# A change to a kernel

A Trainium2 kernel in raw Bass. Each change is traced through the code before it is run; then its result is given, and at the end why.

## The inputs

From the reference program:

~~~python
kernel_name = 'mk_xattn_ffn_d1_seqx_r2_a49de9'
~~~

The reference program's inputs, by name, type and shape:

~~~text
x: float32 [2, 2048, 512]
ctx_768: float32 [2, 77, 384]
L0_xattn_Wq: float32 [512, 512]
L0_xattn_Wk: float32 [384, 512]
L0_xattn_Wv: float32 [384, 512]
L0_xattn_Wo: float32 [512, 512]
L0_xattn_bo: float32 [512]
L0_ffn_gate_w: float32 [8, 512]
L0_ffn_w1: float32 [8, 512, 2048]
L0_ffn_w2: float32 [8, 2048, 512]
~~~

## The kernel

This version passes the check below. Parts that the changes do not touch are left out, as marked.

~~~python
import concourse.bass as bass
from concourse import mybir
from concourse.alu_op_type import AluOpType as ALU
from contextlib import ExitStack
import math
F32 = mybir.dt.float32
# ... lines 7 to 12 stand in the diff
B, S, D = 2, 2048, 512
H, HD = 8, 64
J, CK = 77, 384
E, F = 8, 2048
CAP = 2 * S // E
KD, KC, KF = D // P, CK // P, F // P
# ... lines 19 to 29 left out
CT = CAP // P
# ... lines 31 to 35 left out
SC, OC = HALF + GC, D // 2 + GC
def xattn_expert_choice(nc, x, ctx, wq, wk, wv, wo, bo, gate_w, w1, w2, out):
    xn2_rows = nc.dram_tensor("xn2_rows", (B * S, D), F32, kind="Internal").ap()
    x_blk = x.rearrange("b (n t p) d -> (b n) p t d", t=TPB, p=P)
    out_blk = out.rearrange("b (n t p) d -> (b n) p t d", t=TPB, p=P)
    out_rows = out.rearrange("b s d -> (b s) d")
    xn2_blk = xn2_rows.rearrange("(n t p) d -> n p t d", t=TPB, p=P)
# ... lines 43 to 49 stand in the diff
            fixed_at[0] += -(-math.prod(shape[1:]) * SIZE[dt] // 32) * 32
            return nc.alloc_sbuf_tensor_at(name, shape, dt, offset=off)
        ARENA = SB_END - 176128
        def put(name, off, shape, dt=F32):
            assert ARENA + off + math.prod(shape[1:]) * SIZE[dt] <= SB_END
            return nc.alloc_sbuf_tensor_at(name, shape, dt, offset=ARENA + off)
        def lookup(name, shape, dt=F32):
            off = lookup_at[0]
            lookup_at[0] += -(-math.prod(shape[1:]) * SIZE[dt] // 32) * 32
            assert lookup_at[0] <= 26624
            return put(name, off, shape, dt)
        def sem(name):
            return top.enter_context(nc.semaphore(name))
        ident = fixed("ident", [P, P])
# ... lines 64 to 87 left out
        tok_idx = fixed("tok_idx", [P, COLS, CT], U32)
        tok_gate = fixed("tok_gate", [P, COLS, CT])
        XB = put("XB", 135168, [P, 2, TPB, D])
        XN = put("XN", 151552, [P, TPB, D])
# ... lines 92 to 115 left out
        ps = top.enter_context(nc.psum_tensor("ps", [P, 8, 512], F32))
# ... lines 117 to 132 left out
        G, GF = 4, KF // 4
        w_at = fixed_at[0]
        w1_raw = fixed("w1_raw", [P, 2, KD, GF * P])
        w2_raw = fixed("w2_raw", [P, 2, GF, D])
# ... lines 137 to 156 left out
        c_ident = sem("c_ident")
        c_zero = sem("c_zero")
        c_const = sem("c_const")
        CONSTS = 16
        c_vx = sem("c_vx")
        d_ctx, d_gw, d_wk, d_wv, d_wq, d_wo, d_bo = (sem(f"d_{n}") for n in "ctx gw wk wv wq wo bo".split())
        p_ctxT = sem("p_ctxT")
        e_ctxT = sem("e_ctxT")
        p_kv = sem("p_kv")
        e_kv = sem("e_kv")
        p_wqT = sem("p_wqT")
        e_wqT = [sem(f"e_wqT{i}") for i in range(2)]
        p_fold = sem("p_fold")
        e_vxh, e_vxl, e_woh, e_wol, e_boh, e_bol = (sem(f"e_{n}") for n in "vxh vxl woh wol boh bol".split())
        e_hi = sem("e_hi")
        e_lo = sem("e_lo")
# ... lines 173 to 186 left out
        d_x = [sem(f"d_x{i}") for i in range(2)]
        d_xr = [sem(f"d_xr{i}") for i in range(2)]
        d_x1 = [sem(f"d_x1{i}") for i in range(2)]
        d_xn2 = [sem(f"d_xn2{i}") for i in range(2)]
        (v_st1, v_mv1, g_ve1, g_rs1, g_nb1, a_xn, p_xT, a_xTh, v_xTl, p_s, v_nmax, a_exp, v_rec, g_prob,
         p_tails, p_pT, a_tails, v_tails, a_pTh, v_pTl, p_o, v_x1, v_lg, g_nm2, a_sq2, g_var2, g_ve2, g_rs2, g_nb2, a_xn2, g_ring,
         g_sd, v_gmax, v_gsub, a_gexp, v_grec, v_gate) = (sem(n) for n in (
# ... lines 194 to 196 left out
        g_bo, e_gsum, e_gmean, e_gcen, e_gbo, e_gdiag, p_gwT, e_gwT, e_gw, e_gwl, p_woT, e_woT, p_wog = (
            sem(n) for n in ("g_bo e_gsum e_gmean e_gcen e_gbo e_gdiag p_gwT e_gwT e_gw e_gwl p_woT e_woT "
# ... lines 199 to 203 left out
        def sp_setup(sp):
# ... lines 205 to 214 left out
            for h in range(2):
                sp.dma_start(bo_m[0:1, h * OC:h * OC + D // 2],
                             bo[h * (D // 2):(h + 1) * (D // 2)].unsqueeze(0)).then_inc(d_bo, 16)
            sp.dma_start(XB[:, 1], x_blk[1]).then_inc(d_x[1], 16)
        def pool_setup(pool):
            pool.memset(ident[:], 0.0).then_inc(c_zero, 1)
# ... lines 221 to 232 left out
            pool.memset(over_d[:], 1.0 / D).then_inc(c_const, 1)
            pool.memset(minus_over_d[:], -1.0 / D).then_inc(c_const, 1)
# ... lines 235 to 344 left out
        def act_fold(act, n):
            act.wait_ge(p_fold, n + 1)
            src, hi, _ = fold_bufs(n)
            nc.scalar.activation(hi, src, ACT.Copy).then_inc(e_hi, 1)
        def dve_fold(dve, n):
            dve.wait_ge(e_hi, n + 1)
            src, hi, lo = fold_bufs(n)
            nc.vector.tensor_tensor(lo, src, hi.bitcast(F32), ALU.subtract).then_inc(e_lo, 1)
# ... lines 353 to 362 left out
        def act_setup(act):
            act.dma_start(gw_sb[:], gate_w).then_inc(d_gw, 16)
            act.dma_start(bo_b, bo.unsqueeze(0).broadcast_to([E, D])).then_inc(d_gw, 16)
            def wqT_even(t):
                act.wait_ge(p_wqT, t + 1)
                nc.scalar.activation(wqT[:, t, :], ps[:, WQ_BANKS[t], :], ACT.Copy).then_inc(e_wqT[0], 1)
            wqT_even(0)
            wqT_even(2)
            for n in range(NA):
                act_fold(act, n)
                if n == 0:
                    act.wait_ge(e_gwT, 1)
                    for b in range(B):
                        nc.scalar.activation(gate_cols(AH, b), gate_w_cols(), ACT.Copy).then_inc(e_gw, 1)
# ... lines 377 to 398 left out
        def dve_setup(dve):
# ... lines 400 to 440 left out
            for n in range(NA):
# ... lines 442 to 445 left out
                if n == 1:
                    dve.wait_ge(e_gw, B)
                    for b in range(B):
                        nc.vector.tensor_tensor(gate_cols(AL, b), gate_w_cols(), gate_cols(AH, b).bitcast(F32),
                                                ALU.subtract).then_inc(e_gwl, 1)
# ... lines 451 to 454 left out
                if n >= 5:
                    for m in range(2 * KD * (n - 5) // 3, 2 * KD * (n - 4) // 3):
# ... lines 457 to 459 left out
                        nc.vector.tensor_tensor(to, src, hi.bitcast(F32), ALU.subtract).then_inc(e_vxl, 1)
# ... lines 461 to 464 left out
        XR = put("XR", 143360, [P, 2, TPB, D])
        rows_in = [t[:].rearrange("p b t d -> p (b t) d") for t in (XB, XR)]
# ... lines 467 to 504 left out
        (s_init, s_bits, s_cand, s_hit, s_cnt, s_tot, s_kept, s_thr, s_link, s_mask, s_before, s_placed,
         s_vals, h_hot, h_used, h_found, h_fsum, h_idx) = (sem(n) for n in (
# ... lines 507 to 549 left out
        def dve_round(dve, b, k):
# ... lines 551 to 565 left out
            nc.vector.tensor_tensor(u32(cand), each_cand(threshold(b, k).bitcast(U32)), u32(bits), ALU.bitwise_or).then_inc(s_cand, 1)
# ... lines 567 to 658 left out
        def dve_found(dve, m, bank):
# ... lines 660 to 667 left out
            nc.vector.tensor_tensor(flat_gate[:, bass.ds(c * CT, CT)], fsum[:], found[:, 4, :],
                                    ALU.add).then_inc(h_idx, 1)
        PLAIN = (0, 1, E, E + 1)
        NPE = len(PLAIN) // B
        LOOKUPS = PLAIN + tuple(b * E + e for e in range(NPE, E) for b in range(B))
        f_raw = [sem(f"f_raw{i}") for i in range(2)]
        (f_w1h, f_w2h, f_w1l, f_w2l, f_up, f_gelu, f_hh, f_h, f_down, f_out, f_tr, f_eTh, f_eTl, f_ya, f_yd, f_rows,
         f_scat) = (sem(f"f_{n}") for n in
# ... lines 676 to 682 left out
        def sp_weights(sp, gg):
            e, g = PLAIN[gg // G] % E, gg % G
            if gg >= 2:
                sp.wait_ge(f_w2l, GF * (gg - 1))
            sp.dma_start(w1_raw[:, gg % 2], group_w1(e, g)).then_inc(f_raw[gg % 2], 16)
            sp.dma_start(w2_raw[:, gg % 2], group_w2(e, g)).then_inc(f_raw[gg % 2], 16)
        def sp_attention(sp):
# ... lines 690 to 713 left out
            for i in range(NBLK - 4, LAST + 1):
                step(i, i % 2, lambda n: 0 <= n < NBLK)
                if i == NBLK - 4:
                    for gg in range(2):
                        sp_weights(sp, gg)
# ... lines 719 to 753 left out
        def pool_gather(pool, i, qs=range(CT)):
            c = PLAIN[i]
            if 0 in qs:
                pool.wait_ge(h_idx, i + 1)
            if i == 0 and 0 in qs:
                pool.wait_ge(a_xn, NBLK)
# ... lines 760 to 766 stand in the diff
                                        in_offset=bass.IndirectOffsetOnAxis(ap=tok_idx[:, c, q:q + 1], axis=0),
                                        ).then_inc(f_rows, 16)
        def pool_attention(pool):
            def step(i, u, half, has):
# ... lines 771 to 811 left out
        def act_xTh(act, n):
            act.wait_ge(p_xT, n + 1)
            nc.scalar.activation(xTh[:], x_banks(n), ACT.Copy).then_inc(a_xTh, 1)
        def act_attention(act):
# ... lines 816 to 828 left out
            def step(i, u, half, has):
                if has(i - 1):
                    pTh, _ = probs_at(i)
                    act.wait_ge(p_tails, i)
                    nc.scalar.activation(pTh[0:TAIL, :, NCH - 1, :], tails, ACT.Copy).then_inc(a_tails, 1)
                    act.wait_ge(p_pT, i)
                    for tiles in transposed_parts(i):
                        nc.scalar.activation(pTh[:, tiles, 0:NCH - 1, :], transposed_at(tiles),
                                             ACT.Copy).then_inc(a_pTh, 1)
# ... lines 838 to 876 left out
        def dve_gate_scores(dve, n):
# ... lines 878 to 880 left out
            nc.vector.tensor_tensor(gsub[:], glog[:], gmax[:].unsqueeze(2).broadcast_to([P, TPB, E]),
                                    ALU.subtract).then_inc(v_gsub, 1)
# ... lines 883 to 908 left out
        def dve_xTl(dve, n):
            dve.wait_ge(a_xTh, n + 1)
            nc.vector.tensor_tensor(xTl[:], x_banks(n), xTh[:].bitcast(F32), ALU.subtract).then_inc(v_xTl, 1)
        def dve_wo_low(dve, c):
            dve.wait_ge(e_woh, c + 1)
            nc.vector.tensor_tensor(main_cols(wol, c), main_cols(wo_sb, c), main_cols(woh, c).bitcast(F32),
                                    ALU.subtract).then_inc(e_wol, 1)
        def dve_attention(dve):
# ... lines 917 to 924 left out
            def step(i, u, half, has):
# ... lines 926 to 928 left out
                if has(i - 1):
                    dve.wait_ge(a_tails, i)
                    nc.vector.tensor_tensor(pTl[0:TAIL, :, NCH - 1, :], tails,
                                            pTh[0:TAIL, :, NCH - 1, :].bitcast(F32),
                                            ALU.subtract).then_inc(v_tails, 1)
# ... lines 934 to 937 left out
                if has(i - 1):
                    for m, tiles in enumerate(transposed_parts(i)):
                        dve.wait_ge(a_pTh, i + m)
                        nc.vector.tensor_tensor(pTl[:, tiles, 0:NCH - 1, :], transposed_at(tiles),
                                                pTh[:, tiles, 0:NCH - 1, :].bitcast(F32),
                                                ALU.subtract).then_inc(v_pTl, 1)
# ... lines 944 to 958 left out
                if at(i, 0):
# ... lines 960 to 962 left out
                    nc.vector.tensor_tensor(bo_l[:], bo_m[:], bo_h[:].bitcast(F32), ALU.subtract).then_inc(e_bol, 1)
# ... lines 964 to 980 left out
                if at(i, FIRST):
                    dve.wait_ge(e_woh, KD + 1)
                    nc.vector.tensor_tensor(wo_gate_cols(wol), wo_gate_sums(), wo_gate_cols(woh).bitcast(F32),
                                            ALU.subtract).then_inc(e_wol, 1)
# ... lines 985 to 1171 left out
        first_w1h, first_w1l, first_w2h, first_w2l = (
            [put(f"{name}_{n}", 43008 + 4096 * m + 2048 * n, shape, F32R) for n in range(2)]
            for m, (name, shape) in enumerate((("first_w1h", [P, KD, P]), ("first_w1l", [P, KD, P]),
                                               ("first_w2h", [P, D]), ("first_w2l", [P, D]))))
# ... lines 1176 to 1179 left out
        eTh = [put(f"eTh{i}", (26624, 118784)[i], [P, KD, CAP], F32R) for i in range(2)]
        eTl = [put(f"eTl{i}", (34816, 126976)[i], [P, KD, CAP], F32R) for i in range(2)]
        hf = put("hf", 151552, [P, 2, CAP])
        hh = put("hh", 155648, [P, S3, CAP], F32R)
        hl = put("hl", 161792, [P, S3, CAP], F32R)
        Y = put("Y", 167936, [P, CT, D])
        NS = E - NPE
        NG = NS * G
        NPR = 7
        Th = put("Th", 0, [P, NPR, 2, CAP], F32R)
        Tl = put("Tl", 28672, [P, NPR, 2, CAP], F32R)
        Tf = put("Tf", 28672, [P, NPR, 2, CAP])
        Wh = put("Wh", 57344, [P, NPR, 2, 2, P], F32R)
        Wl = put("Wl", 71680, [P, NPR, 2, 2, P], F32R)
        Wf = put("Wf", 71680, [P, NPR, 2, 2, P])
        v2h = put("v2h", 86016, [P, GF, D], F32R)
        v2l = put("v2l", 94208, [P, GF, D], F32R)
        hhS = put("hhS", 102400, [P, B, GF, CAP], F32R)
        hlS = put("hlS", 118784, [P, B, GF, CAP], F32R)
        hfS = put("hfS", 118784, [P, B, GF, CAP])
        YS = put("YS", 159744, [P, B * CT, D])
        u2 = put("u2", 151552, [P, 2, CAP])
        u1 = put("u1", 155648, [P, CAP])
        u7 = put("u7", 157696, [P, CAP])
        A11, A12, SS2, SS3, SS1, A22, SS4 = range(NPR)
        B11, B21, TT2, TT3, TT1, TT4, B22 = range(NPR)
# ... lines 1206 to 1208 left out
        PRODUCTS = ((A11, 0), (A12, 0), (A11, 1), (A12, 1), (SS2, 0), (SS3, 0), (SS2, 1), (SS1, 0), (SS3, 1),
                    (SS1, 1), (A22, 0), (SS4, 0), (A22, 1), (SS4, 1))
        NU = len(PRODUCTS)
        HIDDEN = ((0, 0), (0, 2), (1, 1), (1, 3), (0, 1), (1, 0), (0, 3), (1, 2))
        W_ORDER = (A11, A12, A22, SS1, SS2, SS4, SS3)
        W_SUMS = {SS1: 1, SS2: 2, SS4: 3, SS3: 4}
        W_SUMS_READ = {SS1: 2, SS2: 3, SS4: 3, SS3: 4}
        D_BANKS = (2, 3, 0)
# ... lines 1217 to 1229 stand in the diff
            raw = w1_raw[:, n % 2].rearrange("p k (q two f) -> p k q two f", two=2, f=P)
            return raw[:, k:k + 2, :, half, :]
        SECOND_AT = (8, 12)
        ROUNDS_AT = tuple(range(3, KF))
        CHOICE_AT = KF + 2
        def rounds_in(n):
            if n not in ROUNDS_AT:
                return None, None
            k = n - ROUNDS_AT[0] + sum(q < n for q in SECOND_AT)
# ... lines 1239 to 1245 stand in the diff
        HOT_AT = {1: 4, **{m: HOTS[m - 2] for m in range(2, len(LOOKUPS))}}
        FOUND_AT = {1: 6, **{m: q + 1 for m, q in HOT_AT.items() if m > 1}}
        hot_of = {q: m for m, q in HOT_AT.items()}
# ... lines 1249 to 1261 stand in the diff
                    sp.wait_ge(s_Wl, NPR * (n - 2) + 3)
                    sp.wait_ge(s_sum, 4 * (n - 1))
# ... lines 1264 to 1269 stand in the diff
            def scatter(i):
                c = PLAIN[i]
                if i:
                    pool.wait_ge(f_scat, i * CT * 16)
# ... lines 1274 to 1279 left out
                                            out_offset=bass.IndirectOffsetOnAxis(ap=tok_idx[:, c, q:q + 1], axis=0),
                                            in_=Y[:, q, :], in_offset=None, compute_op=ALU.add,
                                            ).then_inc(f_scat, 16)
            def gather_pair(x, b):
# ... lines 1284 to 1292 stand in the diff
                                            ).then_inc(s_rows, 16)
            def scatter_pair(x, j):
                c, q = j // CT * E + NPE + x, j % CT
                if j == 0 and x:
                    pool.wait_ge(s_scat, 16 * ND * x)
                elif j == 0:
                    pool.wait_ge(f_scat, 16 * CT * len(PLAIN))
                pool.wait_ge(s_ev, ND * (x * G + G - 1) + j + 1)
                pool.indirect_dma_start(out=out_rows,
                                        out_offset=bass.IndirectOffsetOnAxis(ap=tok_idx[:, c, q:q + 1], axis=0),
                                        in_=YS[:, j, :], in_offset=None, compute_op=ALU.add,
                                        ).then_inc(s_scat, 16)
            def t_low(x, j):
                for m, idx in enumerate(T_SUMS):
                    pool.wait_ge(s_Th, 4 * (2 * x + j) + m + 1)
                    pool.tensor_tensor(Tl[:, idx, j], Tf[:, idx, j], Th[:, idx, j].bitcast(F32),
                                       ALU.subtract).then_inc(s_Tl, 1)
            pool_mean2(pool, NBLK - 1)
            pool_rstd2(pool, NBLK - 1)
            for u in range(2):
                pool.wait_ge(d_xn2[u], 16 * NBLK // 2)
                pool.wait_ge(d_x1[u], 16 * NBLK // 2)
            for i in range(len(PLAIN) - 1):
# ... lines 1316 to 1323 stand in the diff
            for n in range(NG):
                x, g = divmod(n, G)
                if g == 0 and x + 1 < NS:
                    gather_pair(x + 1, 0)
                    gather_pair(x + 1, 1)
                if g == G - 1:
                    for j in range(ND):
                        scatter_pair(x, j)
                        if x + 1 < NS and j in (3, 5):
                            t_low(x + 1, j // 2 - 1)
        def act_weights(act, n):
            gg, j = divmod(n, GF)
            if j == 0:
                act.wait_ge(f_raw[gg % 2], 32 * (gg // 2 + 1))
            if n >= 2 + S1:
                act.wait_ge(f_up, n - S1 + 1)
            nc.scalar.activation(w1_at(n)[0], w1_raw[:, gg % 2, :, j * P:(j + 1) * P], ACT.Copy).then_inc(f_w1h, 1)
            if n >= 2 + S2:
                act.wait_ge(f_down, n - S2 + 1)
            nc.scalar.activation(w2_at(n)[0], w2_raw[:, gg % 2, j, :], ACT.Copy).then_inc(f_w2h, 1)
        def dve_weights(dve, n):
            gg, j = divmod(n, GF)
            dve.wait_ge(f_w1h, n + 1)
            nc.vector.tensor_tensor(w1_at(n)[1], w1_raw[:, gg % 2, :, j * P:(j + 1) * P],
                                    w1_at(n)[0].bitcast(F32), ALU.subtract).then_inc(f_w1l, 1)
            dve.wait_ge(f_w2h, n + 1)
# ... lines 1350 to 1357 stand in the diff
                                    ALU.subtract).then_inc(f_eTl, 1)
        def pe_token_chunk(pe, i, k, bank):
            if k == 0:
                pe.wait_ge(f_rows, 16 * CT * (i + 1))
            if bank == 6:
                pe.wait_ge(f_eTl, i * KD + k)
            for c in range(CT):
                last = nc.tensor.transpose(ps[:, bank, c * P:(c + 1) * P],
                                           rows_in[0][:, c, k * P:(k + 1) * P], ident[:])
            last.then_inc(f_tr, 1)
        def act_experts(act):
            def slot(n):
# ... lines 1370 to 1379 left out
                if n == 2:
                    act_gate_exp(act, NBLK - 1)
                    act_normalise(act, X1[:, u], rs2, nb2, XN2[:, u], g_nb2, a_xn2, NBLK - 1)
# ... lines 1383 to 1390 stand in the diff
                    for idx in W_ORDER[0:3]:
                        w_high(0, idx)
                if n == T_AT[3] + 2:
                    t_high(0, 1)
                    for idx in W_ORDER[3:5]:
                        w_high(0, idx)
# ... lines 1397 to 1411 stand in the diff
                    nc.scalar.activation(Th[:, idx, j], Tf[:, idx, j], ACT.Copy).then_inc(s_Th, 1)
            def w_high(n, idx):
                if idx == W_ORDER[0]:
                    act.wait_ge(s_raw1[n % 2], 16 * (n // 2 + 1))
                    if n:
                        act.wait_ge(s_prod, NU * n)
                if idx in W_SUMS:
                    act.wait_ge(s_sum, 4 * n + W_SUMS[idx])
                    src = Wf[:, idx]
                else:
                    src = w_block(n, idx)
                nc.scalar.activation(Wh[:, idx], src, ACT.Copy).then_inc(s_Wh, 1)
            def w2_high(n, fs):
                if fs[0] == 0:
                    act.wait_ge(s_raw2[n % 2], 16 * (n // 2 + 1))
                    if n:
                        act.wait_ge(s_dn, ND * n)
                    else:
                        act.wait_ge(f_down, NPL)
                for f in fs:
                    nc.scalar.activation(v2h[:, f], w2_raw[:, n % 2, f, :], ACT.Copy).then_inc(s_v2h, 1)
            def hidden(n, m):
                b, f = HIDDEN[m]
                q = f // 2
                if (b, f % 2) == (0, 0):
                    act.wait_ge(s_c11, 2 * n + q + 1)
                    src = hfS[:, b, f]
                elif (b, f % 2) == (1, 1):
                    act.wait_ge(s_c22, 2 * n + q + 1)
                    src = hfS[:, b, f]
                elif (b, f % 2) == (0, 1):
                    act.wait_ge(s_c21, 2 * n + q + 1)
                    src = hfS[:, b, f]
                else:
                    act.wait_ge(s_prod, NU * n + 12 + 2 * q)
                    src = ps[:, ALPHA[q], :]
                nc.scalar.activation(hhS[:, b, f], src, ACT.Gelu)
                nc.scalar.activation(hfS[:, b, f], src, ACT.Gelu).then_inc(s_gelu, 1)
            def keep_u2(n, q):
                act.wait_ge(s_prod, NU * n + 5 + 2 * q)
                nc.scalar.activation(u2[:, q], ps[:, ALPHA[q], :], ACT.Copy).then_inc(s_u2, 1)
            def keep_u1(n, q):
                act.wait_ge(s_prod, NU * n + 1 + 2 * q)
                act.wait_ge(s_c11, 2 * n + q)
                nc.scalar.activation(u1[:], ps[:, ALPHA[q], :], ACT.Copy).then_inc(s_u1, 1)
            def keep_u7(n, q):
                act.wait_ge(s_prod, NU * n + 6 + 3 * q)
                act.wait_ge(s_c22, 2 * n + q)
                nc.scalar.activation(u7[:], ps[:, GAMMA[q], :], ACT.Copy).then_inc(s_u7, 1)
            def group(n):
                x, g = divmod(n, G)
# ... lines 1463 to 1471 left out
                keep_u2(n, 1)
                hidden(n, 2)
                keep_u7(n, 1)
# ... lines 1475 to 1491 stand in the diff
                slot(n)
                if n % KF == KF - 1:
                    i = n // KF
                    if i:
                        act.wait_ge(f_scat, 16 * CT * i)
                    for c in range(CT // 2, CT):
# ... lines 1498 to 1501 left out
                        nc.scalar.activation(Y[:, c, :], ps[:, c, :], ACT.Copy,
                                             scale=tok_gate[:, PLAIN[i], c:c + 1]).then_inc(f_ya, 1)
            for n in range(NG):
                group(n)
        def dve_experts(dve):
            def slot(n):
# ... lines 1508 to 1515 left out
                dve.wait_ge(f_hh, n + 1)
                nc.vector.tensor_tensor(hl[:, n % S3], hf[:, n % 2, :], hh[:, n % S3].bitcast(F32),
                                        ALU.subtract).then_inc(f_h, 1)
# ... lines 1519 to 1526 stand in the diff
                    dve_one_hot(hot_of[n])
                if n == 2:
                    dve_vals(0, E // 2, E - 2)
                if n == KF + 1:
# ... lines 1531 to 1546 left out
                if n == T_AT[3]:
                    for idx in (SS1, SS2, SS4, SS3):
                        w_sum(0, idx)
                if n == T_AT[3] + 2:
                    for idx in W_ORDER[0:3]:
                        w_low(0, idx)
# ... lines 1553 to 1571 stand in the diff
                a11, a12, a21, a22 = (w_block(n, i) for i in (A11, A12, -1, A22))
                if idx == SS1:
                    dve.wait_ge(s_raw1[n % 2], 16 * (n // 2 + 1))
                    if n:
                        dve.wait_ge(s_prod, NU * n)
                    one, two, op = a21, a22, ALU.add
                elif idx == SS2:
                    dve.wait_ge(s_sum, 4 * n + 1)
                    one, two, op = Wf[:, SS1], a11, ALU.subtract
                elif idx == SS4:
                    dve.wait_ge(s_sum, 4 * n + 2)
                    one, two, op = a12, Wf[:, SS2], ALU.subtract
                else:
                    one, two, op = a11, a21, ALU.subtract
                nc.vector.tensor_tensor(Wf[:, idx], one, two, op).then_inc(s_sum, 1)
            def w_low(n, idx):
                dve.wait_ge(s_Wh, NPR * n + W_ORDER.index(idx) + 1)
                if idx in W_SUMS:
                    dve.wait_ge(s_sum, 4 * n + W_SUMS_READ[idx])
# ... lines 1591 to 1593 left out
                nc.vector.tensor_tensor(Wl[:, idx], src, Wh[:, idx].bitcast(F32), ALU.subtract).then_inc(s_Wl, 1)
            def w2_low(n, fs):
                for f in fs:
                    dve.wait_ge(s_v2h, GF * n + f + 1)
                    nc.vector.tensor_tensor(v2l[:, f], w2_raw[:, n % 2, f, :], v2h[:, f].bitcast(F32),
                                            ALU.subtract).then_inc(s_v2l, 1)
            def c11(n, q):
                dve.wait_ge(s_prod, NU * n + 2 + 2 * q)
                dve.wait_ge(s_u1, 2 * n + q + 1)
                nc.vector.tensor_tensor(hfS[:, 0, 2 * q], ps[:, BETA[q], :], u1[:], ALU.add).then_inc(s_c11, 1)
            def c22(n, q):
                dve.wait_ge(s_prod, NU * n + 8 + 2 * q)
                dve.wait_ge(s_u7, 2 * n + q + 1)
                nc.vector.tensor_tensor(hfS[:, 1, 2 * q + 1], ps[:, ALPHA[q], :], u7[:], ALU.add).then_inc(s_c22, 1)
            def c21(n, q):
                dve.wait_ge(s_prod, NU * n + 11 + 2 * q)
                dve.wait_ge(s_u2, 2 * n + q + 1)
                nc.vector.tensor_tensor(hfS[:, 0, 2 * q + 1], ps[:, GAMMA[q], :], u2[:, q],
                                        ALU.add).then_inc(s_c21, 1)
            def low(n, m):
                b, f = HIDDEN[m]
                dve.wait_ge(s_gelu, ND * n + m + 1)
                nc.vector.tensor_tensor(hlS[:, b, f], hfS[:, b, f], hhS[:, b, f].bitcast(F32),
                                        ALU.subtract).then_inc(s_hid, 1)
            def evict(n, j):
# ... lines 1619 to 1621 left out
                dve.wait_ge(s_dn, ND * n + j + 1)
                if g == 0:
                    if j == 0 and x:
                        dve.wait_ge(s_scat, 16 * ND * x)
                    elif j == 0:
                        dve.wait_ge(f_scat, 16 * CT * len(PLAIN))
                    nc.vector.tensor_scalar(YS[:, j], src, gate, None, ALU.mult).then_inc(s_ev, 1)
                else:
                    if j == 0:
                        dve.wait_ge(s_ev, ND * n)
                    nc.vector.scalar_tensor_tensor(out=YS[:, j], in0=src, scalar=gate, in1=YS[:, j],
                                                   op0=ALU.mult, op1=ALU.add).then_inc(s_ev, 1)
            def group(n):
                x, g = divmod(n, G)
                more, last = n + 1 < NG, g == G - 1 and x + 1 < NS
                c11(n, 0)
                c11(n, 1)
# ... lines 1639 to 1642 left out
                c22(n, 0)
                low(n, 2)
                c22(n, 1)
                c21(n, 0)
                low(n, 3)
                low(n, 4)
                c21(n, 1)
# ... lines 1650 to 1658 left out
                    w_low(n + 1, A11)
                evict(n, 0)
                evict(n, 1)
                if more:
# ... lines 1663 to 1681 stand in the diff
                slot(n)
                if n % KF == KF - 1:
                    i = n // KF
                    if i:
                        dve.wait_ge(f_scat, 16 * CT * i)
                    for c in range(CT // 2):
                        dve.wait_ge(f_out, i * (CT - 1) + c + 1)
                        nc.vector.tensor_scalar(Y[:, c, :], ps[:, c, :], tok_gate[:, PLAIN[i], c:c + 1],
# ... lines 1690 to 1692 left out
        def pe_experts(pe):
            def up(n):
                i, f = divmod(n, KF)
# ... lines 1696 to 1700 left out
                for k in range(KD):
                    if f == 0:
                        pe.wait_ge(f_eTl, i * KD + k + 1)
                    th, tl = eTh[i % 2][:, k, :], eTl[i % 2][:, k, :]
# ... lines 1705 to 1709 left out
            def down(n):
                f = n % KF
                pe.wait_ge(f_h, n + 1)
                pe.wait_ge(f_w2l, n + 1)
                for c in range(CT):
# ... lines 1715 to 1718 left out
                    last = nc.tensor.matmul(ps[:, c, :], tl, wh, start=False, stop=(f == KF - 1))
                    if f == KF - 1 and c < CT - 1:
                        last.then_inc(f_out, 1)
                last.then_inc(f_down, 1)
            def slot(n):
# ... lines 1724 to 1732 left out
                    pe_before(pe, 1, 1)
                if n % KF >= 2:
                    down(n - 2)
                if rounds_in(n)[0] is not None:
# ... lines 1737 to 1766 stand in the diff
                bank = CHAIN[idx][q]
                if q == 0:
                    pe.wait_ge(s_Wl, NPR * n + W_ORDER.index(idx) + 1)
                if g == 0 and q == 0:
                    if idx == B11:
                        pe.wait_ge(s_Td, 4 * x + 3)
                    elif idx == B21:
                        pe.wait_ge(s_Td, 4 * x + 4)
                    elif idx in T_SUMS:
                        pe.wait_ge(s_Tl, 8 * x + 5 + T_SUMS.index(idx))
                if idx == A11:
                    if n:
                        pe.wait_ge(s_gelu, ND * (n - 1) + 6 + 2 * q)
                    elif q == 0:
                        pe.wait_ge(f_gelu, NPL)
                if idx == A12 and q == 1:
                    if n:
                        pe.wait_ge(s_ev, ND * (n - 1) + 6)
                    else:
                        pe.wait_ge(f_yd, CT // 2 * len(PLAIN) - 1)
                if idx == SS3 and q == 1 and n == 0:
                    pe.wait_ge(f_yd, CT // 2 * len(PLAIN))
                if idx == SS2:
                    pe.wait_ge(s_u1, 2 * n + q + 1)
                if idx == SS1:
                    pe.wait_ge(s_u2, 2 * n + q + 1)
                if idx == A22:
                    pe.wait_ge(s_u7, 2 * n + q + 1)
                if idx == SS4:
                    pe.wait_ge(s_c22, 2 * n + q + 1)
                go_on = dict(skip_group_check=idx not in OPENS)
                for k in range(2):
                    wh, wl = Wh[:, idx, k, q, :], Wl[:, idx, k, q, :]
                    th, tl = Th[:, idx, k, :], Tl[:, idx, k, :]
# ... lines 1801 to 1803 left out
                last.then_inc(s_prod, 1)
            def down_chunk(n, j, t):
                b, c = divmod(j, CT)
                f = F_ORDER[b][t]
                bank = D_BANKS[j % 3]
                if t == 0:
                    if j < 2 and n:
                        pe.wait_ge(s_ev, ND * (n - 1) + 7 + j)
                    elif j < 2:
                        pe.wait_ge(f_ya, CT // 2 * len(PLAIN) - 1 + j)
                    elif j >= 3:
                        pe.wait_ge(s_ev, ND * n + j - 2)
                if c == 0:
                    pe.wait_ge(s_hid, ND * n + HIDDEN.index((b, f)) + 1)
                if j == 0:
                    pe.wait_ge(s_v2l, GF * n + f + 1)
                wh, wl = v2h[:, f], v2l[:, f]
# ... lines 1821 to 1823 left out
                last = nc.tensor.matmul(ps[:, bank, :], tl, wh, start=False, stop=(t == GF - 1))
                if t == GF - 1:
                    last.then_inc(s_dn, 1)
            def group(n):
                x, g = divmod(n, G)
                for m in range(NU):
                    product(n, m)
                for j in range(2):
                    for t in range(GF - 1):
                        down_chunk(n, j, t)
# ... lines 1834 to 1841 stand in the diff
                slot(n)
            for n in range(NG):
                group(n)
        with nc.Block() as block:
# ... lines 1846 to 1887 left out
~~~

## The check

Each version is built for the chip and then run in the instruction-level simulator with its race detector on. The run must end, and the outputs must be finite and agree with the reference within bounds. A version can fail by a data race, a semaphore race, a deadlock, NaN or inf, wrong values, a read of memory that it has not written, or a refusal by the build. The simulator fills memory that was never written with NaN and refuses most reads of bytes that still belong to an earlier tile. The race detector takes semaphore waits and drains, with what follows from them, as order. Queue order serves between TensorE's matmuls and transposes, except in the row-tile case below; on another engine it does not order a compute instruction's write after an earlier compute instruction's read, whatever the distance. It also counts as data races, when nothing orders them, two engines on one PSUM bank and 32-partition quadrant, reads included; two matmuls from different row tiles of one tiling mode into one bank and quadrant; and two Pool instructions in which different Q7 cores both read or both write the same 16 partitions, the cores being counted from each operand's start partition. A wait on an engine's compute instruction covers its earlier compute instructions. Most reads of SBUF or PSUM bytes last written under another tensor's name are refused, padding included.

## Change 1, to the kernel above

~~~diff
--- before.py
+++ after.py
@@ -7,6 +7,7 @@
 F32R = mybir.dt.float32r
 BF16 = mybir.dt.bfloat16
 U32 = mybir.dt.uint32
+U16 = mybir.dt.uint16
 ACT = mybir.ActivationFunctionType
 AX = mybir.AxisListType
 P = 128
@@ -43,7 +44,7 @@
     top = ExitStack()
     with top:
         SB_BASE, SB_END = 16512, 229344
-        SIZE = {F32: 4, F32R: 4, U32: 4, BF16: 2}
+        SIZE = {F32: 4, F32R: 4, U32: 4, BF16: 2, U16: 2}
         fixed_at, lookup_at = [SB_BASE], [0]
         def fixed(name, shape, dt=F32):
             off = fixed_at[0]
@@ -760,7 +761,7 @@
                 for u in range(2):
                     pool.wait_ge(d_xn2[u], 16 * NBLK // B // 2)
             elif i:
-                pool.wait_ge(f_tr, i * KD)
+                pool.wait_ge(f_eTl, i * KD)
             src = xn2_rows[0:S, :] if i == 0 else xn2_rows
             for q in qs:
                 pool.indirect_dma_start(out=rows_in[0][:, q, :], out_offset=None, in_=src,
@@ -1217,13 +1218,51 @@
         ND = B * CT
         F_ORDER = ((0, 2, 1, 3), (1, 3, 0, 2))
         T_SUMS = (TT2, TT3, TT1, TT4)
-        T_BANKS = ((5, 6), (7, 1))
-        T_AT = (54, 56, 58, 60)
+        T_AT = (57, 58, 59, 60)
+        r_split, r_turn, r_word = (sem(n) for n in "r_split r_turn r_word".split())
+        TURNED = ((1,), (3,), (0, 1), (0, 0)) + tuple((x, b) for x in range(1, NS) for b in range(B))
+        def turned(key):
+            return 2 * (TURNED.index(key) + 1)
+        planes = [put(f"planes{i}", (26624, 118784)[i], [P, CT, 2 * D], U16) for i in range(2)]
+        turned_planes = [put(f"turned_planes{i}", (34816, 126976)[i], [P, CT * 2 * D], U16) for i in range(2)]
+        def planes_of(key):
+            if len(key) == 2 and key[0]:
+                m = ((key[0] - 1) * G + 1 + key[1]) % 2
+                return (w2_raw[:, m].bitcast(U16),
+                        w1_raw[:, m].rearrange("p k f -> p (k f)").bitcast(U16))
+            m = key[0] % 2 if len(key) == 1 else 0
+            return planes[m][:], turned_planes[m][:]
+        def rows_of(key):
+            return rows_in[key[1] if len(key) == 2 else 0]
+        def act_split(key, a):
+            rows = rows_of(key).bitcast(U16).rearrange("p q (d h) -> p h q d", h=2)
+            halves = planes_of(key)[0]
+            for h in range(2):
+                last = nc.scalar.activation(halves[:, 2 * a:2 * a + 2, h * D:(h + 1) * D],
+                                            rows[:, h, 2 * a:2 * a + 2], ACT.Copy)
+            last.then_inc(r_split, 1)
+        def sp_turn(sp, key, a):
+            halves, out = planes_of(key)
+            sp.wait_ge(r_split, turned(key) - 1 + a)
+            sp.dma_start(out[:, a * 4 * CAP:(a + 1) * 4 * CAP].rearrange("p (j t) -> p j t", t=P),
+                         halves[:, 2 * a:2 * a + 2].rearrange("p q c -> p (q c)"), transpose=True).then_inc(r_turn, 16)
+        def act_words(act, key, a):
+            words = rows_of(key).bitcast(U16).rearrange("p c (q t h) -> p h q c t", h=2, t=P)
+            out = planes_of(key)[1][:, a * 4 * CAP:(a + 1) * 4 * CAP].rearrange("p (q h c t) -> p h q c t", h=2, c=KD, t=P)
+            act.wait_ge(r_split, turned(key))
+            act.wait_ge(r_turn, 16 * (turned(key) - 1 + a))
+            for h in range(2):
+                for q in range(2):
+                    last = nc.scalar.activation(words[:, h, 2 * a + q], out[:, h, q], ACT.Copy)
+            last.then_inc(r_word, 1)
+        SPLIT_AT, WORDS_AT, CHUNKS_AT = (10, 11), (12, 13), {13: (0,), 14: (1,), 15: (2, 3)}
+        PAIR_SPLIT_AT = {(0, 1): (50, 51), (0, 0): (53, 54)}
+        PAIR_WORDS_AT = {(0, 1): (52, 53), (0, 0): (55, 56)}
         s_raw1 = [sem(f"s_raw1_{i}") for i in range(2)]
         s_raw2 = [sem(f"s_raw2_{i}") for i in range(2)]
-        (s_prod, s_u1, s_c11, s_u2, s_u7, s_c22, s_c21, s_gelu, s_hid, s_sum, s_Wh, s_Wl, s_v2h, s_v2l, s_dn, s_ev, s_tr, s_Ta,
+        (s_prod, s_u1, s_c11, s_u2, s_u7, s_c22, s_c21, s_gelu, s_hid, s_sum, s_Wh, s_Wl, s_v2h, s_v2l, s_dn, s_ev, s_Ta,
          s_T2, s_Td, s_Th, s_Tl, s_rows, s_scat) = (sem(f"s_{n}") for n in (
-             "prod u1 c11 u2 u7 c22 c21 gelu hid sum Wh Wl v2h v2l dn ev tr Ta T2 Td Th Tl rows scat").split())
+             "prod u1 c11 u2 u7 c22 c21 gelu hid sum Wh Wl v2h v2l dn ev Ta T2 Td Th Tl rows scat").split())
         def w_block(n, idx):
             k = {A11: 0, A12: 2, A22: 2, -1: 0}[idx]
             half = {A11: 0, A12: 0, A22: 1, -1: 1}[idx]
@@ -1239,7 +1278,6 @@
             return (k, k + 1) if n in SECOND_AT else (None, k)
         assert rounds_in(ROUNDS_AT[-1])[1] == ROUNDS - 1
         VALS_AT = CHOICE_AT + 4
-        TURNS = tuple(range(KF // 2, KF, 2))
         TURNS_1 = tuple(range(KF // 2 + 3, KF - 1))
         HOTS = [q for q in range(VALS_AT + 1, 3 * KF + 4)
                 if q % KF == KF - 1 or (q % KF > 1 and q % 2 == int(q < 2 * KF))]
@@ -1249,13 +1287,25 @@
         found_of = {q: m for m, q in FOUND_AT.items()}
         def turn(n):
             i, f = divmod(n, KF)
-            turns = TURNS_1 if i == 1 else TURNS
-            return turns.index(f) if i + 1 < len(PLAIN) and f in turns else None
+            return TURNS_1.index(f) if i == 1 and f in TURNS_1 else None
         def sp_experts(sp):
             for gg in range(2, G * len(PLAIN)):
                 sp_weights(sp, gg)
+                if gg in (G, 3 * G):
+                    for a in range(2):
+                        sp_turn(sp, (gg // G,) if gg == G else (3,), a)
+                if gg >= 4 * G - 2:
+                    for a in range(2):
+                        sp_turn(sp, (0, 4 * G - 1 - gg), a)
             for n in range(NG):
                 e, g = NPE + n // G, n % G
+                key = ((n - 2) // G + 1, (n - 2) % G - 1) if n >= 2 else None
+                if key in TURNED:
+                    sp.wait_ge(s_Wl, NPR * (n - 2) + 3)
+                    sp.wait_ge(s_sum, 4 * (n - 1))
+                    for a in range(2):
+                        sp_turn(sp, key, a)
+                    sp.wait_ge(r_word, turned(key))
                 if n < 2:
                     sp.wait_ge(f_w2l, NPL - GF * (1 - n))
                 else:
@@ -1264,6 +1314,8 @@
                 sp.dma_start(w1_raw[:, n % 2], group_w1(e, g)).then_inc(s_raw1[n % 2], 16)
                 if n >= 2:
                     sp.wait_ge(s_v2l, GF * (n - 1))
+                if key in TURNED:
+                    sp.wait_ge(r_turn, 16 * turned(key))
                 sp.dma_start(w2_raw[:, n % 2], group_w2(e, g)).then_inc(s_raw2[n % 2], 16)
             sp.wait_ge(s_scat, 16 * ND * NS)
         def pool_experts(pool):
@@ -1284,9 +1336,10 @@
                 c = b * E + NPE + x
                 pool.wait_ge(h_idx, LOOKUPS.index(c) + 1)
                 if x:
-                    pool.wait_ge(s_tr, 4 * x)
+                    pool.wait_ge(s_Ta, 4 * x)
+                    pool.wait_ge(s_Td, 4 * x)
                 elif b == 0:
-                    pool.wait_ge(f_tr, KD * len(PLAIN))
+                    pool.wait_ge(f_eTl, KD * len(PLAIN))
                 for q in range(CT):
                     pool.indirect_dma_start(out=rows_in[b][:, q, :], out_offset=None, in_=xn2_rows,
                                             in_offset=bass.IndirectOffsetOnAxis(ap=tok_idx[:, c, q:q + 1], axis=0),
@@ -1316,8 +1369,8 @@
                 pool_gather(pool, i + 1)
                 if i == len(PLAIN) - 2:
                     gather_pair(0, 1)
+                    gather_pair(0, 0)
                 scatter(i)
-            gather_pair(0, 0)
             t_low(0, 0)
             t_low(0, 1)
             scatter(len(PLAIN) - 1)
@@ -1350,8 +1403,15 @@
             nc.vector.tensor_tensor(w2_at(n)[1], w2_raw[:, gg % 2, j, :], w2_at(n)[0].bitcast(F32),
                                     ALU.subtract).then_inc(f_w2l, 1)
         def act_token_chunk(act, i, k, bank):
-            act.wait_ge(f_tr, i * KD + k + 1)
+            act.wait_ge(f_tr, i // 2 * KD + k + 1)
             nc.scalar.activation(eTh[i % 2][:, k, :], ps[:, bank, :], ACT.Copy).then_inc(f_eTh, 1)
+        def act_turned_chunk(act, i, k):
+            act.wait_ge(r_word, turned((i,)))
+            nc.scalar.activation(eTh[i % 2][:, k, :], rows_in[0][:, k, :], ACT.Copy).then_inc(f_eTh, 1)
+        def dve_turned_chunk(dve, i, k):
+            dve.wait_ge(f_eTh, i * KD + k + 1)
+            nc.vector.tensor_tensor(eTl[i % 2][:, k, :], rows_in[0][:, k, :], eTh[i % 2][:, k, :].bitcast(F32),
+                                    ALU.subtract).then_inc(f_eTl, 1)
         def dve_token_chunk(dve, i, k, bank):
             dve.wait_ge(f_eTh, i * KD + k + 1)
             nc.vector.tensor_tensor(eTl[i % 2][:, k, :], ps[:, bank, :], eTh[i % 2][:, k, :].bitcast(F32),
@@ -1383,8 +1443,27 @@
                 k = turn(n - 1)
                 if k is not None:
                     act_token_chunk(act, (n - 1) // KF + 1, k, 6)
+                i, f = divmod(n, KF)
+                if (i + 1,) in TURNED:
+                    if f == SPLIT_AT[0]:
+                        act.wait_ge(f_rows, 16 * CT * (i + 2))
+                    if f in SPLIT_AT:
+                        act_split((i + 1,), SPLIT_AT.index(f))
+                    if f in WORDS_AT:
+                        act_words(act, (i + 1,), WORDS_AT.index(f))
+                    for k in CHUNKS_AT.get(f, ()):
+                        act_turned_chunk(act, i + 1, k)
+                for key in ((0, 1), (0, 0)):
+                    if n in PAIR_WORDS_AT[key]:
+                        act_words(act, key, PAIR_WORDS_AT[key].index(n))
+                    if n == PAIR_SPLIT_AT[key][0]:
+                        act.wait_ge(s_rows, 16 * CT * (2 - key[1]))
+                        if key == (0, 0):
+                            act.wait_ge(r_turn, 16 * turned((0, 1)))
+                    if n in PAIR_SPLIT_AT[key]:
+                        act_split(key, PAIR_SPLIT_AT[key].index(n))
                 if n - 1 in T_AT:
-                    t_stage(0, T_AT.index(n - 1), (6, 7))
+                    t_stage(0, T_AT.index(n - 1))
                 if n == T_AT[1] + 2:
                     t_high(0, 0)
                 if n == T_AT[3] + 1:
@@ -1397,15 +1476,20 @@
                 if n == T_AT[3] + 3:
                     for idx in W_ORDER[5:]:
                         w_high(0, idx)
-            def t_stage(x, s, banks):
+            def t_stage(x, s):
                 j = s // 2
-                act.wait_ge(s_tr, 4 * x + s + 1)
+                if s == 0:
+                    act.wait_ge(r_word, turned((x, int(x > 0))))
+                    if x:
+                        act.wait_ge(s_prod, NU * G * x)
+                    else:
+                        act.wait_ge(h_idx, len(LOOKUPS))
+                x0, x1 = (r[:, j + 2 * (s % 2), :] for r in rows_in)
                 if s % 2 == 0:
-                    nc.scalar.activation(Th[:, B11, j], ps[:, banks[0], :], ACT.Copy)
-                    nc.scalar.activation(Tf[:, TT3, j], ps[:, banks[1], :], ACT.Copy).then_inc(s_Ta, 1)
+                    nc.scalar.activation(Th[:, B11, j], x0, ACT.Copy).then_inc(s_Ta, 1)
                 else:
-                    nc.scalar.activation(Th[:, B21, j], ps[:, banks[0], :], ACT.Copy)
-                    nc.scalar.activation(Th[:, B22, j], ps[:, banks[1], :], ACT.Copy).then_inc(s_Ta, 1)
+                    nc.scalar.activation(Th[:, B21, j], x0, ACT.Copy)
+                    nc.scalar.activation(Th[:, B22, j], x1, ACT.Copy).then_inc(s_Ta, 1)
             def t_high(x, j):
                 act.wait_ge(s_Td, 4 * x + 2 * j + 2)
                 for idx in T_SUMS:
@@ -1475,17 +1559,26 @@
                 for m in range(3, len(HIDDEN)):
                     hidden(n, m)
                 last = g == G - 1 and x + 1 < NS
+                key = (x + 1, g - 1)
                 if n + 1 < NG:
-                    for idx in W_ORDER[0:6]:
+                    for idx in W_ORDER[0:3]:
                         w_high(n + 1, idx)
-                    if last:
-                        t_stage(x + 1, 0, T_BANKS[0])
-                    w_high(n + 1, W_ORDER[6])
+                    if key in TURNED:
+                        act.wait_ge(s_rows, 16 * ND * (x + 2))
+                        act.wait_ge(s_v2l, GF * (n + 1))
+                        act_split(key, 0)
+                    for idx in W_ORDER[3:]:
+                        w_high(n + 1, idx)
+                    if key in TURNED:
+                        act_split(key, 1)
+                        act_words(act, key, 0)
+                        act_words(act, key, 1)
                 if last:
-                    t_stage(x + 1, 1, T_BANKS[1])
-                    t_stage(x + 1, 2, T_BANKS[0])
+                    t_stage(x + 1, 0)
+                    t_stage(x + 1, 1)
+                    t_stage(x + 1, 2)
                     t_high(x + 1, 0)
-                    t_stage(x + 1, 3, T_BANKS[1])
+                    t_stage(x + 1, 3)
                     t_high(x + 1, 1)
             act.wait_ge(p_o, NBLK * TPB)
             for n in range(NPL):
@@ -1519,8 +1612,12 @@
                 k = turn(n - 1)
                 if k is not None:
                     dve_token_chunk(dve, (n - 1) // KF + 1, k, 6)
+                i, f = divmod(n, KF)
+                if (i + 1,) in TURNED:
+                    for k in CHUNKS_AT.get(f, ()):
+                        dve_turned_chunk(dve, i + 1, k)
                 if n - 1 in T_AT:
-                    t_stage(0, T_AT.index(n - 1), (6, 7))
+                    t_stage(0, T_AT.index(n - 1))
                 if n in found_of:
                     dve_found(dve, found_of[n], BANK[1])
                 if n in hot_of:
@@ -1553,19 +1650,19 @@
                 if n == T_AT[3] + 3:
                     for idx in W_ORDER[3:]:
                         w_low(0, idx)
-            def t_stage(x, s, banks):
+            def t_stage(x, s):
                 j = s // 2
-                x0, x1 = ps[:, banks[0], :], ps[:, banks[1], :]
+                x0, x1 = (r[:, j + 2 * (s % 2), :] for r in rows_in)
                 dve.wait_ge(s_Ta, 4 * x + s + 1)
                 if s % 2 == 0:
                     nc.vector.tensor_tensor(Tl[:, B11, j], x0, Th[:, B11, j].bitcast(F32), ALU.subtract)
-                    nc.vector.tensor_tensor(Tf[:, TT1, j], Tf[:, TT3, j], x0, ALU.subtract).then_inc(s_Td, 1)
+                    nc.vector.tensor_tensor(Tf[:, TT1, j], x1, x0, ALU.subtract).then_inc(s_Td, 1)
                 else:
                     dve.wait_ge(s_Td, 4 * x + s)
                     nc.vector.tensor_tensor(Tf[:, TT2, j], x1, Tf[:, TT1, j], ALU.subtract).then_inc(s_T2, 1)
                     nc.vector.tensor_tensor(Tl[:, B21, j], x0, Th[:, B21, j].bitcast(F32), ALU.subtract)
                     nc.vector.tensor_tensor(Tl[:, B22, j], x1, Th[:, B22, j].bitcast(F32), ALU.subtract)
-                    nc.vector.tensor_tensor(Tf[:, TT3, j], x1, Tf[:, TT3, j], ALU.subtract)
+                    nc.vector.tensor_tensor(Tf[:, TT3, j], x1, rows_in[1][:, j, :], ALU.subtract)
                     dve.wait_ge(s_T2, 2 * x + j + 1)
                     nc.vector.tensor_tensor(Tf[:, TT4, j], x0, Tf[:, TT2, j], ALU.subtract).then_inc(s_Td, 1)
             def w_sum(n, idx):
@@ -1663,19 +1760,19 @@
                     w_low(n + 1, A12)
                     w_low(n + 1, A22)
                 if last:
-                    t_stage(x + 1, 0, T_BANKS[0])
+                    t_stage(x + 1, 0)
                 evict(n, 2)
                 if more:
                     for idx in W_ORDER[3:]:
                         w_low(n + 1, idx)
                 if last:
-                    t_stage(x + 1, 1, T_BANKS[1])
+                    t_stage(x + 1, 1)
                 evict(n, 3)
                 if last:
-                    t_stage(x + 1, 2, T_BANKS[0])
+                    t_stage(x + 1, 2)
                 evict(n, 4)
                 if last:
-                    t_stage(x + 1, 3, T_BANKS[1])
+                    t_stage(x + 1, 3)
                 for j in range(5, ND):
                     evict(n, j)
             for n in range(NPL):
@@ -1737,30 +1834,9 @@
                     pe_round(pe, 1, rounds_in(n)[0])
                 if turn(n) is not None:
                     pe_token_chunk(pe, n // KF + 1, turn(n), 6)
-                if n in T_AT:
-                    t_stage(0, T_AT.index(n), (6, 7))
                 if n % KF == KF - 1:
                     down(n - 1)
                     down(n)
-            def t_stage(x, s, banks):
-                k = s // 2 + 2 * (s % 2)
-                if s == 0:
-                    pe.wait_ge(s_rows, 16 * ND * (x + 1))
-                if x == 0:
-                    if s == 0:
-                        pe.wait_ge(h_idx, len(LOOKUPS))
-                        pe.wait_ge(f_eTl, KD * len(PLAIN))
-                    else:
-                        pe.wait_ge(s_Td, s)
-                elif s == 1:
-                    pe.wait_ge(s_gelu, ND * G * x)
-                elif s >= 2:
-                    pe.wait_ge(s_Td, 4 * x + s - 1)
-                for b in range(B):
-                    for c in range(CT):
-                        last = nc.tensor.transpose(ps[:, banks[b], c * P:(c + 1) * P],
-                                                   rows_in[b][:, c, k * P:(k + 1) * P], ident[:])
-                last.then_inc(s_tr, 1)
             def product(n, m):
                 idx, q = PRODUCTS[m]
                 x, g = divmod(n, G)
@@ -1834,8 +1910,6 @@
                 for j in range(2):
                     down_chunk(n, j, GF - 1)
                 for j in range(2, ND):
-                    if g == G - 1 and x + 1 < NS and 2 <= j < 6:
-                        t_stage(x + 1, j - 2, T_BANKS[j % 2])
                     for t in range(GF):
                         down_chunk(n, j, t)
             for n in range(NPL):
~~~

### Trace

1. Hunks in order.
   - U16 is added to the dtype names and to SIZE.
   - `pool_gather` waits on f_eTl instead of f_tr.
   - New semaphores r_split, r_turn and r_word. New buffers planes0/1 (26624, 118784) and turned_planes0/1 (34816, 126976). New helpers `act_split`, `sp_turn` and `act_words`.
   - T_BANKS and s_tr go, and T_AT moves to 57..60.
   - `turn` keeps PE transposes only for i = 1.
   - `sp_experts` issues transposing DMAs.
   - `gather_pair` waits on s_Ta/s_Td or f_eTl, and `gather_pair(0, 0)` moves into the loop.
   - New turned-chunk functions are added for ACT and DVE.
   - The ACT slots get split, words and chunk work, the DVE slots chunk work, and the ACT groups split and words work.
   - `t_stage` reads rows_in instead of PSUM, and PE's `t_stage` is removed.

2. Shapes. CAP = 512, CT = 4 and KD = 4. Each plane is 4*1024*2 = 8192 bytes, exactly the size of eTh or eTl. rows_in[b] is [P, 4, 512] F32. `act_split` puts the low and high u16 halves side by side, 512 each. ScalarE computes in fp32, so integers below 65536 survive the copy. Is the turned layout consistent? in[t, j*128+p] lands at out[p, j, t] with j = q*8 + h*4 + c, and `"p (q h c t) -> p h q c t"` reads it so. The words go to row c, column (2a+q)*128+t, which is the eT layout. A 2-byte transpose from SP into SBUF with 128 partitions meets the transpose constraints.

3. Overlay of planes1 for key (1,). Split runs at slots 10 and 11, words at 12 and 13, chunks at 13 to 15. eTh[1] overwrites planes1 only after r_word, and `act_words` has by then waited for the DMA that reads planes1. eTl[1] is written after f_eTh, which follows those words. The later readers see data under the eTh/eTl names.

4. Overlay of planes0. (0,1) splits at 50 and 51, when expert 2's up products (slots 32..47) are finished. (0,0) splits at 53 after `act.wait_ge(r_turn, 16 * turned((0, 1)))`, which is 96, the full count issued so far. Could the DMA of (0,0) overwrite turned_planes0 while the words of (0,1) read it? It waits for r_split 7, incremented by an ACT instruction behind those words in slot 53, so it cannot.

5. Pair stages. Th covers 0..28672 and Tl/Tf 28672..57344, across planes0 and turned_planes0. `t_stage(0, 0)` waits `r_word` at turned((0,0)) = 8, so DMA and words are done. For x ≥ 1 it waits s_prod NU*G*x, which covers PE's last reads of Th and Tl. Removing PE's `t_stage` drops its waits on s_rows, h_idx, f_eTl, s_Td and s_gelu. h_idx reappears in ACT's stage, and PE's products still wait on s_Td and s_Tl.

6. Scratch in w2_raw/w1_raw. For group n, m = n % 2. The act wait s_v2l GF*(n+1) clears w2_raw. SP, at iteration n+2, waits s_Wl NPR*n+3 and s_sum 4(n+1) before writing w1_raw. The next weight load waits r_word for w1_raw and r_turn in full for w2_raw. These buffers are protected.

7. Deadlock. SP at gg = 4 waits f_w2l 12, then r_split 1 and 2. At gg = 15 it waits f_w2l 56, then turns (0,0), while ACT's words come at slots 55 and 56. The placement of the `act_weights` calls is left out. In the group part, ACT in group n needs SP iteration n+2, which needs only iteration n+1 and the splits of group n. No cycle appears in the printed lines.

8. r_turn by hand. SP issues `sp_turn` for a = 0 after r_split 1 and for a = 1 after r_split 2. It does not wait for the first to complete, and both do `.then_inc(r_turn, 16)`. ACT executes `act.wait_ge(r_split, turned(key))` and then, for a = 0, `act.wait_ge(r_turn, 16 * (turned(key) - 1 + a))`. For key (1,) that is r_turn ≥ 16.

9. Can the value 16 come from other increments? Both splits are complete by then, so the second DMA may be in flight together with the first. The DMA page of the Trainium skill says completion is not FIFO per issuing engine. It adds that two in-flight DMAs on one semaphore can satisfy an intermediate wait with the later one's engine increments. The wait for 16 can therefore be met by a mixture, and the words for a = 0 would read unturned bytes. No line between the two `sp_turn` calls orders them. The other keys repeat this at 48, 80, 112 and onward.

10. s_rows shows the same. `gather_pair(0, 1)` and `gather_pair(0, 0)` are issued back to back, four increments of 16 each. The second needs only h_idx and f_eTl 16, reached at slot 47. ACT at slot 50 waits `16 * CT * (2 - key[1])` = 64 for (0,1). Some of those 64 can come from the (0,0) gathers, because nothing holds them until the first pair has landed. The old code waited for all 128.

11. Is this idiom harmless elsewhere in the passing code? The visible DMA waits avoid it: s_raw1, s_raw2, f_raw and d_x are split by parity, f_scat is waited in full before the next scatter, and f_rows is waited in full per gather. The new partial waits break that discipline.

12. Forecast. Layout, overlays and order of buffers close. The remaining fault is the partial wait on a shared DMA semaphore, met first at r_turn ≥ 16 for key (1,) and again at s_rows ≥ 64. A semaphore race is the expected report. The data race behind it would be second, and a pass would need DMA completions on one queue to count as ordered.

Verdict before the run: it fails with a semaphore race (chance of passing: 35 in 100).

### Result

The version failed with a semaphore race.

~~~text
SemaphoreRace: Activation (I-2495) waits for semaphore $223 r_turn >= 16, which can be met by SP (I-350) (incremented it to 16) and also by SP (I-352) (incremented it to 32): on hardware the wait may pass after either.
~~~

## Trying a fix

Steps 8 and 9 found this: `r_turn >= 16` is the wait in `act_words` for key (1,), and I-350 and I-352 are the two unordered `sp_turn` transposes, a = 0 and a = 1. Step 10's `s_rows` wait for 64 has the same slip; both waits must take the full issued count.

~~~diff
--- before.py
+++ after.py
@@ -1251,5 +1251,5 @@
             out = planes_of(key)[1][:, a * 4 * CAP:(a + 1) * 4 * CAP].rearrange("p (q h c t) -> p h q c t", h=2, c=KD, t=P)
             act.wait_ge(r_split, turned(key))
-            act.wait_ge(r_turn, 16 * (turned(key) - 1 + a))
+            act.wait_ge(r_turn, 16 * turned(key))
             for h in range(2):
                 for q in range(2):
@@ -1458,5 +1458,5 @@
                         act_words(act, key, PAIR_WORDS_AT[key].index(n))
                     if n == PAIR_SPLIT_AT[key][0]:
-                        act.wait_ge(s_rows, 16 * CT * (2 - key[1]))
+                        act.wait_ge(s_rows, 16 * ND)
                         if key == (0, 0):
                             act.wait_ge(r_turn, 16 * turned((0, 1)))
~~~

Both transposes of a key must now land before its words. The next key's splits follow those words on ACT, so no further increment can meet the wait. All eight gathers must land before slot 50; the later four need `f_eTl` 16, due at slot 47, so no cycle appears, and no semaphore is added. What remains is a second fault in the overlays or the left-out slot order that the first report hid. Chance of passing: 77 in 100.

The patched version passed the check.

The run confirms that the reported race is gone; no chip was used, and the `s_rows` edit, untested alone, is not proven necessary. The patch cures the fault but adds order: a = 0 words wait for the a = 1 transpose, and the (0,1) split waits for the (0,0) gathers. Those overlaps are given up. "both waits must take the full issued count" is too strong: a semaphore per half and per pair would also serve. "no cycle appears" rested partly on left-out slot lines.

## Why change 1 failed

The deciding rule is on the Trainium skill's DMA page: completion is not FIFO per issuing engine, and two in-flight DMAs on one semaphore let early engine increments of the later one fill the count. Before the change PE transposed these tiles, and `f_tr` and `s_tr` counted matmul-type instructions that finish in order. A chip could be harmed as well: the page reports stale data measured on trn2 from this sharing, and ACT could read stale bytes in `turned_planes`. That harm was not run here.

The trace in hindsight. The forecast was right, and steps 8 and 9 decided it.

Step 7 is false where it says SP iteration n+2 "needs only iteration n+1 and the splits of group n". It also waits `s_Wl` at NPR*n+3 and `s_sum` at 4(n+1), as step 6 had said. Its deadlock verdict rested partly on left-out lines; the passing run settles that doubt for the patched version, whose fuller waits did not deadlock either.

Step 10's second fault stands by the code: 64 of a possible 128 on `s_rows`. The message does not name it, and no run isolated it. The patched version lacks it, because ACT waits for all 128 before either pair's split.

To carry over. When a change issues two DMAs without waiting for the first, check each wait on their shared semaphore: every increment that the wait does not count must be ordered after the wait, or after the increments that it counts. One queue does not give that order.
